# A change to a kernel

A Trainium2 kernel in raw Bass. Each change is traced through the code before it is run; then its result is given, and at the end why.

## The inputs

The reference program's inputs, by name, type and shape:

~~~text
x: float32 [4, 1024, 256]
ctx_1024: float32 [4, 154, 256]
mask_1x1xSxS2_bk0: bool [1, 1, 1024, 154]
L0_xattn_Wq: float32 [256, 256]
L0_xattn_Wk: float32 [256, 256]
L0_xattn_Wv: float32 [256, 256]
L0_xattn_Wo: float32 [256, 256]
L0_xattn_bo: float32 [256]
L0_ffn_weight: float32 [256, 256]
L0_ffn_bias: float32 [256]
~~~

## The kernel

This version passes the check below. Parts that the changes do not touch are left out, as marked.

~~~python
from contextlib import ExitStack
import concourse.bass as bass
from concourse import mybir
ALU = mybir.AluOpType
ACT = mybir.ActivationFunctionType
X = mybir.AxisListType.X
XY = mybir.AxisListType.XY
F32 = mybir.dt.float32
F16 = mybir.dt.float16
BF16 = mybir.dt.bfloat16
F8 = mybir.dt.float8e4
I32 = mybir.dt.int32
U8 = mybir.dt.uint8
RMAX = bass.bass_isa.ReduceOp.max
P = 128
H = 16
DK = 16
NP = H // 2
G = H // 4
T = 4
R = P * T
LW = 32
KR = 97 + H
KM = 97
NEG = -60000.0
EPS = 1e-5
RS = 64.0
SB = 2
MB = 3
ZX = 10
LAG = 3
NU = T * NP
MZ = 15
CH = 5
NC = G * CH
def units(z):
    return range(min(NU, (NU * z + MZ - 1) // MZ), min(NU, (NU * (z + 1) + MZ - 1) // MZ))
def at(k, per, plus=0):
    return k[0] * (2 * per) + (k[1] * per + plus)
# ... lines 40 to 42 left out
def first(k, d=0):
    return isinstance(k[0], int) and 2 * k[0] + k[1] - d < 0
def xattn_ffn(nc, x, ctx, mask, wq, wk, wv, wo, bo, wf, bf, out):
    B, S, D = x.shape
    SK = ctx.shape[1]
    C = D // P
    L = SK - P
    KP = P + LW
    CT = SK // 2
    NB = B * S // R
    VB = H * LW + G * P
    ST = S // R
# ... lines 55 to 59 left out
    k_dram = nc.dram_tensor("k_dram", (2, D, B * KP), F16, kind="Internal").ap()
    s_dram = nc.dram_tensor("s_dram", (H * R,), F32, kind="Internal").ap()
    r_dram = nc.dram_tensor("r_dram", (2, H * R), F16, kind="Internal").ap()
    with ExitStack() as stack:
        def sb(name, shape, dt):
            return stack.enter_context(nc.sbuf_tensor(name, shape, dt))
        def sem(name):
            return stack.enter_context(nc.semaphore(name))
        ident = sb("ident", [P, P], F32)
        ident16 = sb("ident16", [P, P], F16)
        identb = sb("identb", [P, P], BF16)
        ident8 = sb("ident8", [P, P], F8)
        w_t = sb("w_t", [P, 4, C, D], F32)
        wf_t = sb("wf_t", [P, C, D], BF16)
        bo_all = sb("bo_all", [P, D], F32)
        bf_all = sb("bf_all", [P, D], F32)
        half = sb("half", [P, T], F32)
        k_hi = sb("k_hi", [P, C, B, KP], F16)
        k_lo = sb("k_lo", [P, C, B, KP], F16)
        k_all = sb("k_all", [KR, NP, 2, B, KP], F16)
        k_max = sb("k_max", [KR, NP, 2, KP], F16)
        k_now = sb("k_now", [KR, NP, 2, KP], F16)
        v_all = sb("v_all", [P, B, VB], F32)
# ... lines 83 to 85 left out
        col_part = sb("col_part", [P, SK], F32)
        col_keep = sb("col_keep", [P, SK], F32)
        mask_own = sb("mask_own", [P, ST * T, KP], F16)
# ... lines 89 to 94 stand in the diff
        mv_a = sb("mv_a", [P, T, 2], F32)
        ve_a = sb("ve_a", [P, 2, T], F32)
        rs_a = sb("rs_a", [P, 3, T], F32)
        xn = sb("xn", [P, T, D], F32)
# ... lines 99 to 101 left out
        q_st = sb("q_st", [KR, 2, NP, R], F16)
# ... lines 103 to 110 left out
        spread = sb("spread", [2 * H, C, P], F16)
# ... lines 112 to 115 left out
        x1 = sb("x1", [P, T, D], F32)
# ... lines 117 to 120 left out
        xq = sb("xq", [P, T, D], F8)
        xq_t = sb("xq_t", [P, C, R], BF16)
        x1_bf = sb("x1_bf", [P, T, D], F32)
        ff = sb("ff", [P, T, D], F16)
# ... lines 125 to 135 stand in the diff
        spare = o_t[:].rearrange("p a g r -> p (a g r)")
# ... lines 137 to 144 stand in the diff
        bias_in = sem("bias_in")
        x_a_in = [sem("x_a_in0"), sem("x_a_in1")]
# ... lines 147 to 163 stand in the diff
        lna_dve = sem("lna_dve")
        lna_stats = sem("lna_stats")
# ... lines 166 to 171 left out
        qlo_out = sem("qlo_out")
# ... lines 173 to 207 left out
            sem(f"past_{e}") for e in ("sp", "pool", "act", "dve", "pe"))
# ... lines 209 to 211 left out
        def _(sp):
            def load_x_a(k):
                if not first(k, 2):
                    sp.wait_ge(xn_ready, at(k, 1, -1))
                sp.sem_inc(past_sp, 1)
                sp.dma_start(x_a[:, k[1]], x_rows[bass.ds(at(k, 1), 1)].rearrange("s p t c -> p (s t) c")
                             ).then_inc(x_a_in[k[1]], 16)
            def send_q(k):
                sp.wait_ge(qhi_out, at(k, C, C))
                sp.wait_ge(qlo_out, at(k, C, C))
                for n, part in enumerate((q_hi, q_lo)):
                    sp.dma_start(q_dram[k[1], n].rearrange("(c p) r -> p c r", p=P), part[:]).then_inc(q_sent, 16)
            def stack_q(k, half):
                sp.wait_ge(q_sent, at(k, 32, 32))
                if not first(k, 2):
                    sp.sem_inc(past_sp, 1)
                    sp.wait_ge(sc_done, at(k, NC, (half - 3) * NC // 2))
                for n, part in enumerate((0, 0, 1)):
                    sp.dma_start(q_st[32 * n:32 * n + 32, k[1], 4 * half:4 * half + 4],
                                 q_dram[k[1], part].rearrange("(p d) r -> d p r", d=32)[:, 4 * half:4 * half + 4]
                                 ).then_inc(q_stacked[k[1]][half], 16)
# ... lines 233 to 251 left out
            def send_reciprocals(k):
# ... lines 253 to 258 left out
                sp.dma_start(rs_row[:, :], r_dram.rearrange("i (h r) -> (i h) r", r=R)).then_inc(rsrow_in, 16)
# ... lines 260 to 263 left out
            def k_max_for(b, half):
                sp.dma_start(half_of(k_max[:].rearrange("r p s k -> r (p s) k"), half), half_of(keys_of(b), half)
                             ).then_inc(kmax_in[half], 16)
            def k_now_for(b, half):
                sp.dma_start(half_of(k_now[:].rearrange("r p s k -> r (p s) k"), half), half_of(keys_of(b), half)
                             ).then_inc(know_in[half], 16)
            def v_now_for(b, half):
                W = VB // 4
                sp.dma_start(v_now[:].rearrange("p (m n) -> p m n", m=2)[:, :, W * half:W * half + W],
# ... lines 273 to 315 stand in the diff
                j, n, a = ahead(k, -1), ahead(k, 1), ahead(k, 2)
                if more > 1:
                    load_x_a(a)
                if more > 0:
                    stack_q(n, 1)
                if back and k[1] == 0:
                    sp.wait_ge(sc_done, at(k, NC))
# ... lines 323 to 327 left out
                if back and k[1] == 0:
                    sp.wait_ge(pv_done, at(k, G))
# ... lines 330 to 369 left out
        def _(pool):
            pool.sem_inc(y_ready, 1)
            nc.gpsimd.memset(ident[:, :], 0.0).then_inc(pool_const, 1)
            nc.gpsimd.memset(half[:, :], -0.5).then_inc(pool_const, 1)
# ... lines 374 to 392 stand in the diff
                pool.wait_ge(lna_pool, at(k, 3, 1))
                pool.wait_ge(mask_dve, 2)
                nc.gpsimd.tensor_tensor(rs_a[:, 1], rs_a[:, 0], row_keep[:, T * k[1]:T * k[1] + T], ALU.mult
                                        ).then_inc(lna_pool, 1)
                pool.wait_ge(lna_pool, at(k, 3, 2))
                nc.gpsimd.tensor_tensor(rs_a[:, 2], rs_a[:, 1], ve_a[:, 1], ALU.mult).then_inc(lna_pool, 1)
                pool.wait_ge(lna_pool, at(k, 3, 3))
                if not first(k, 1):
                    pool.wait_ge(xt_done, at(k, C))
                pool.sem_inc(past_pool, 1)
                for t in range(T):
                    last = nc.gpsimd.tensor_scalar(xn[:, t], x_a[:, k[1], t], rs_a[:, 1, t:t + 1],
                                                   rs_a[:, 2, t:t + 1], ALU.mult, ALU.add)
                last.then_inc(xn_ready, 1)
# ... lines 407 to 419 left out
            def ln_c(k):
# ... lines 421 to 423 left out
                nc.gpsimd.tensor_tensor(rs_c[:, 0], ve_c[:, 0], half[:, :], ALU.pow).then_inc(lnc_pool, 1)
                pool.wait_ge(lnc_pool, at(k, 2, 1))
                nc.gpsimd.tensor_tensor(rs_c[:, 1], rs_c[:, 0], ve_c[:, 1], ALU.mult).then_inc(lnc_pool, 1)
# ... lines 427 to 431 left out
            def finish(k):
                pool.wait_ge(x1bf_ready, at(k, 1, 1))
                pool.wait_ge(ff_out, at(k, C, C))
                nc.gpsimd.tensor_tensor(y[:, k[1]], x1_bf[:], ff[:], ALU.add).then_inc(y_ready, 1)
                pool.wait_ge(y_ready, at(k, 1, 2))
                pool.sem_inc(past_pool, 1)
                pool.dma_start(out_rows[bass.ds(at(k, 1), 1)].rearrange("s p t c -> p (s t) c"), y[:, k[1]]
                               ).then_inc(stored[k[1]], 16)
# ... lines 440 to 449 stand in the diff
                    ln_a(ahead(k, 2))
                if back > 1:
                    finish(ahead(k, -2))
                if back > 0:
# ... lines 454 to 468 left out
            finish(LAST)
            pool.wait_ge(stored[0], 16 * B)
# ... lines 471 to 488 stand in the diff
                    if not first(k, 1) and c == 0:
                        act.wait_ge(q_done, at(k, C))
                    nc.scalar.activation(xn_t[:, c], ps[:, GP + c], ACT.Copy).then_inc(xt_out, 1)
            def q_high(k, c):
                act.wait_ge(q_done, at(k, C, c + 1))
                if not first(k, 1) and c == 0:
                    act.wait_ge(q_sent, at(k, 32))
                nc.scalar.activation(q_hi[:, c], ps[:, GP + c], ACT.Copy).then_inc(qhi_out, 1)
            def max_transposed(k):
# ... lines 498 to 501 left out
                nc.scalar.activation(m_t[:, :], ps[0:H, MX + NU % MB], ACT.Copy).then_inc(mt_out, 1)
            def exps(k, n):
                g = n // CH
                if n % CH == 0 and (not first(k, 1) or g >= 2):
                    act.wait_ge(pv_done, at(k, G, g - 1))
# ... lines 507 to 509 left out
            def heads_out(k, g):
                act.wait_ge(pv_done, at(k, G, g + 1))
                if g == 0 and not first(k, 2):
                    act.wait_ge(a_in[k[1]], at((k[0], 0), 8 * G))
                    act.wait_ge(sums_sent, at(k, 16, -16))
                nc.scalar.activation(o_t[:, k[1], g], ps[:, OB], ACT.Copy).then_inc(ot_out, 1)
            def quantised_transposed(k):
                for c in range(C):
                    act.wait_ge(xqt_done, at(k, C, c + 1))
                    nc.scalar.activation(xq_t[:, c], ps[:, GP + c], ACT.Copy).then_inc(xqt_out, 1)
            def layer_out(k):
                for u in range(C):
# ... lines 522 to 524 left out
                    nc.scalar.activation(ff[:, 2 * u:2 * u + 2].rearrange("p t c -> p (t c)"), ps[:, GP + u],
                                         ACT.Copy).then_inc(ff_out, 1)
            def quantise(k, t):
                if t == 0:
                    act.wait_ge(lnc_pool, at(k, 2, 2))
# ... lines 530 to 544 stand in the diff
                        quantise(i, z)
                    if z == 5 and back > 1:
                        quantised_transposed(i)
                    if z == 7 and back > 1:
# ... lines 549 to 574 left out
        def _(dve):
# ... lines 576 to 583 left out
            def stats_a(k, t):
                if t == 0:
                    dve.wait_ge(x_a_in[k[1]], at((k[0], 0), 8, 16))
                row_stats(x_a[:, k[1]], st_a, lna_dve, t)
            def moments_a(k):
                row_moments(k, st_a, mv_a, lna_dve)
                if not first(k, 1):
                    dve.wait_ge(lna_pool, at(k, 3))
                nc.vector.tensor_scalar(ve_a[:, 0], mv_a[:, :, 1], EPS, None, ALU.add)
                nc.vector.tensor_scalar(ve_a[:, 1], mv_a[:, :, 0], -1.0, None, ALU.mult
                                        ).then_inc(lna_stats, 1)
            def q_low(k, c):
                dve.wait_ge(qhi_out, at(k, C, c + 1))
                if not first(k, 1) and c == 0:
                    dve.wait_ge(q_sent, at(k, 32))
                nc.vector.tensor_tensor(q_lo[:, c], ps[:, GP + c], q_hi[:, c], ALU.subtract
                                        ).then_inc(qlo_out, 1)
# ... lines 601 to 638 left out
            def moments_c(k):
                row_moments(k, st_c, mv_c, lnc_dve)
                if not first(k, 1):
                    dve.wait_ge(lnc_pool, at(k, 2))
# ... lines 643 to 732 stand in the diff
                        for t in ((0,), (1,), (2, 3))[z - 3]:
                            stats_a(a, t)
                        if z == 5:
                            moments_a(a)
# ... lines 737 to 759 left out
                for t in (2 * u, 2 * u + 1):
                    stats_c(LAST, t)
# ... lines 762 to 814 stand in the diff
                    for t in range(T):
                        last = nc.tensor.transpose(ps[:, GP + c, t * P:t * P + P],
                                                   xn[:, t, c * P:c * P + P], ident[:, :])
                    last.then_inc(xt_done, 1)
# ... lines 819 to 824 stand in the diff
                last.then_inc(q_done, 1)
            def transpose_m(k):
                pe.wait_ge(max_red, at(k, T * NP, T * NP))
                for t in range(T):
                    last = nc.tensor.transpose(ps[0:H, MX + NU % MB, t * P:t * P + P], m_neg[:, t], ident[:, :])
                last.then_inc(mt_done, 1)
            def write_out(own):
                def row_scores(k, u):
                    p, t = u // T, u % T
# ... lines 834 to 840 stand in the diff
                        pe.wait_ge(max_red, at(k, NU, u - 1))
                    elif u >= MB:
                        pe.wait_ge(max_red, at(k, NU, u - MB + 1))
                    dst = ps[:, MX + u % MB, 0:2 * SK]
                    last = nc.tensor.matmul(dst, q_st[0:KM, k[1], p, t * P:t * P + P],
                                            k_max[0:KM, p, :, 0:SK], start=True, stop=not own)
                    if own:
                        last = nc.tensor.matmul(
                            dst, ident16[:, :],
                            mask_own[:, T * k[1] + t, None, 0:SK].to_broadcast([P, 2, SK]),
                            start=False, stop=True)
# ... lines 852 to 857 stand in the diff
                        pe.wait_ge(know_in[n // (NC // 2)], at((k[0], 0), 8, 16))
                    if not first(k, 1) or n >= SB:
                        pe.wait_ge(exp_done, at(k, NC, n - SB + 1))
                    bank = ps[:, SC + n % SB]
                    heads = [(c, 0, P, bank)] if c < 4 else [
                        (j, P, KP, ps[32 * j:32 * j + LW, SC + n % SB]) for j in range(4)]
                    for j, lo, hi, dst in heads:
                        last = nc.tensor.matmul(dst, k_now[:, 2 * g + j // 2, j % 2, lo:hi],
                                                q_st[:, k[1], 2 * g + j // 2], start=True, stop=not own)
                        if own:
                            for t in range(T):
                                last = nc.tensor.matmul(dst[:, t * P:t * P + P],
                                                        mask_own[:, T * k[1] + t, lo:hi], ident16[:, :],
                                                        start=False, stop=t == T - 1)
                    last.then_inc(sc_done, 1)
                def values(k, n):
                    g, c = n // CH, n % CH
                    if c == 0:
                        if not first(k, 1) or g > 0:
                            pe.wait_ge(ot_out, at(k, G, g))
                        if g % 2 == 0:
                            pe.wait_ge(vnow_in[g // 2], at((k[0], 0), 8, 16))
                    pe.wait_ge(exp_done, at(k, NC, n + 1))
                    if c < 4:
                        h = 4 * g + c
                        nc.tensor.matmul(ps[32 * c:32 * c + LW, OB], v_now[:, h * LW:(h + 1) * LW],
                                         p_t[:, g % 2, c], start=True, stop=False)
                    else:
# ... lines 886 to 891 stand in the diff
                    elif not first(k, 1):
                        pe.wait_ge(ff_out, at(k, C))
                    for c in range(C):
                        nc.tensor.matmul(ps[:, GP + c], spread[:, c], rs_row[:, :], start=True, stop=True
                                         ).then_inc(rs_spread, 1)
                def output(k, u):
                    if u == 0:
                        pe.wait_ge(at_ready, at(k, C, C))
                    for t in (2 * u, 2 * u + 1):
                        for c in range(C):
                            last = nc.tensor.matmul(ps[:, GP + u, (t % 2) * D:(t % 2 + 1) * D],
                                                    a_t[:, c, t * P:t * P + P], w_t[:, 3, c, :],
                                                    start=c == 0, stop=c == C - 1)
                    last.then_inc(wo_done, 1)
                def transpose_xq(k):
                    pe.wait_ge(xq_ready, at(k, T, T))
                    pe.sem_inc(past_pe, 1)
                    for c in range(C):
                        for t in range(T):
                            last = nc.tensor.matmul(ps[:, GP + c, t * P:t * P + P], xq[:, t, c * P:c * P + P],
                                                    ident8[:, :], start=True, stop=True)
                        last.then_inc(xqt_done, 1)
                def layer(k):
                    pe.wait_ge(xqt_out, at(k, C, C))
                    for u in range(C):
                        for t in (2 * u, 2 * u + 1):
                            for c in range(C):
                                last = nc.tensor.matmul(ps[:, GP + u, (t % 2) * D:(t % 2 + 1) * D],
# ... lines 920 to 922 left out
                def step(k, more=2, back=2):
                    i, j, n, a = ahead(k, -2), ahead(k, -1), ahead(k, 1), ahead(k, 2)
                    for z in range(NC):
# ... lines 926 to 941 left out
                        if more > 0 and z == MZ:
# ... lines 943 to 948 stand in the diff
                            values(j, NC - LAG + z)
# ... lines 950 to 964 left out
                for u in range(C):
# ... lines 966 to 977 stand in the diff
                write_out(True)
# ... lines 979 to 999 left out
~~~

## The check

Each version is built for the chip and then run in the instruction-level simulator with its race detector on. The run must end, and the outputs must be finite and agree with the reference within bounds. A version can fail by a data race, a semaphore race, a deadlock, NaN or inf, wrong values, a read of memory that it has not written, or a refusal by the build. The simulator fills memory that was never written with NaN and refuses most reads of bytes that still belong to an earlier tile. The race detector takes semaphore waits and drains, with what follows from them, as order. Queue order serves between TensorE's matmuls and transposes, except in the row-tile case below; on another engine it does not order a compute instruction's write after an earlier compute instruction's read, whatever the distance. It also counts as data races, when nothing orders them, two engines on one PSUM bank and 32-partition quadrant, reads included; two matmuls from different row tiles of one tiling mode into one bank and quadrant; and two Pool instructions in which different Q7 cores both read or both write the same 16 partitions, the cores being counted from each operand's start partition. A wait on an engine's compute instruction covers its earlier compute instructions. Most reads of SBUF or PSUM bytes last written under another tensor's name are refused, padding included.

## Change 1, to the kernel above

~~~diff
--- before.py
+++ after.py
@@ -89,6 +89,7 @@
         own_part = sb("own_part", [P, 1], F32)
         own_any = sb("own_any", [P, 1], F32)
         own_flag = sb("own_flag", [1, 1], I32)
+        one_row = sb("one_row", [1, R], F16)
         neg_row = sb("neg_row", [1, KP], F16)
         x_a = sb("x_a", [P, 2, T, D], F32)
         st_a = sb("st_a", [P, T, 6], F32)
@@ -125,11 +126,12 @@
         y = sb("y", [P, 2, T, D], F32)
         raw = p_t[:].rearrange("p a c r -> p (a c r)")
         NW = C * D
-        w_raw = raw[:, 0:5 * NW].rearrange("p (i o n) -> p i o n", i=5, o=C)
-        wf_small = raw[:, 5 * NW:6 * NW].rearrange("p (o n) -> p o n", o=C)
-        wf_big = raw[:, 6 * NW:7 * NW].rearrange("p (o n) -> p o n", o=C)
-        wf_8 = raw[:, 7 * NW:7 * NW + NW // 2].bitcast(F8).rearrange("p (i o n) -> p i o n", i=2, o=C)
-        wf_q = raw[:, 8 * NW:8 * NW + NW // 2].bitcast(BF16).rearrange("p (o n) -> p o n", o=C)
+        w_raw = raw[:, 0:4 * NW].rearrange("p (i o n) -> p i o n", i=4, o=C)
+        x1_flat, bf_flat = (a[:].rearrange("p t c -> p (t c)") for a in (x1, x1_bf))
+        wf_raw, wf_small = (x1_flat[:, i * NW:(i + 1) * NW].rearrange("p (o n) -> p o n", o=C) for i in range(2))
+        wf_big = bf_flat[:, 0:NW].rearrange("p (o n) -> p o n", o=C)
+        wf_8 = bf_flat[:, NW:NW + NW // 2].bitcast(F8).rearrange("p (i o n) -> p i o n", i=2, o=C)
+        wf_q = bf_flat[:, NW + NW // 2:2 * NW].bitcast(BF16).rearrange("p (o n) -> p o n", o=C)
         ctx_in = y[0:CT].rearrange("p a t c -> p (a t) c")
         k_ones = x_c[0:H].rearrange("p a t c -> p (a t c)").bitcast(F16)[:, 0:H * KP].rearrange(
             "p (h k) -> p h k", k=KP)
@@ -137,8 +139,11 @@
         ctx_t = spare[:, 0:C * B * SK].rearrange("p (c k) -> p c k", c=C)
         keep = spare[:, C * B * SK:C * B * SK + ST * T * SK].rearrange("p (t k) -> p t k", k=SK)
         ps = stack.enter_context(nc.psum_tensor("ps", [P, 8, 512], F32))
-        wf_ps = ps[:, 0, 0:C * D // 2].bitcast(BF16)
         SC, OB, MX, GP = 0, SB, SB + 1, SB + 1 + MB
+        wf_ps = ps[:, GP, 0:C * D // 2].bitcast(BF16)
+        v_main = v_all[:, :, 0:H * LW].rearrange("p b (n e) -> p b n e", e=2)
+        v_left = [v_all[32 * j:32 * j + L, :, H * LW:VB].rearrange("p b (g n) -> p b g n", g=G)
+                  [:, :, :, 32 * j:32 * j + 32].rearrange("p b g (n e) -> p b g n e", e=2) for j in range(4)]
         ctx_in_s = sem("ctx_in_s")
         w_in = [sem(f"w_in{i}") for i in range(5)]
         mask_in_s = sem("mask_in_s")
@@ -147,17 +152,30 @@
         x_c_in = [sem("x_c_in0"), sem("x_c_in1")]
         pool_const = sem("pool_const")
         dve_const = sem("dve_const")
-        zeroed = sem("zeroed")
+        one_made = sem("one_made")
+        k_zeroed = sem("k_zeroed")
+        k_ones_made = sem("k_ones_made")
+        v_zeroed = sem("v_zeroed")
+        v_ones = sem("v_ones")
+        spread_made = sem("spread_made")
         q_ones = sem("q_ones")
         pro_pe = sem("pro_pe")
         pro_act = sem("pro_act")
-        k_split = sem("k_split")
+        kt_done = sem("kt_done")
+        khi_out = sem("khi_out")
+        klo_out = sem("klo_out")
+        v_done = sem("v_done")
         v_built = sem("v_built")
+        neg_made = sem("neg_made")
         mask_dve = sem("mask_dve")
         mask_pool = sem("mask_pool")
         wf_dve = sem("wf_dve")
+        wf_done = sem("wf_done")
+        wf_out = sem("wf_out")
         k_sent = sem("k_sent")
+        ones_sent = sem("ones_sent")
         k_built = sem("k_built")
+        kmax_built = sem("kmax_built")
         kmax_in = [sem("kmax_in0"), sem("kmax_in1")]
         know_in = [sem("know_in0"), sem("know_in1")]
         vnow_in = [sem("vnow_in0"), sem("vnow_in1")]
@@ -273,43 +291,55 @@
                              v_all[:].rearrange("p b (m n) -> p (b m) n", m=2)[:, bass.ds(b * 2, 2),
                                                                               W * half:W * half + W]
                              ).then_inc(vnow_in[half], 16)
-            for i, w in ((0, wq), (4, wf)):
-                sp.dma_start(w_raw[:, i], w.rearrange("(o p) n -> p o n", p=P)).then_inc(w_in[i], 16)
-            load_x_a((0, 0))
             sp.dma_start(mask_in[:, :, :].rearrange("p (s t) k -> p s t k", s=ST), mask_rows
                          ).then_inc(mask_in_s, 16)
+            load_x_a((0, 0))
+            sp.dma_start(w_raw[:, 0], wq.rearrange("(o p) n -> p o n", p=P)).then_inc(w_in[0], 16)
             load_x_a((0, 1))
+            sp.wait_ge(one_made, 1)
+            sp.dma_start(q_st[KM - 1:KM].rearrange("c i p r -> c (i p) r"),
+                         one_row[:, None, :].to_broadcast([1, 2 * NP, R])).then_inc(q_ones, 16)
             sp.dma_start(bo_all[:, :], bass.AP(bo.tensor, 0, [[0, P], [1, D]])).then_inc(bias_in, 16)
             sp.dma_start(bf_all[:, :], bass.AP(bf.tensor, 0, [[0, P], [1, D]])).then_inc(bias_in, 16)
-            sp.wait_ge(q_ones, 1)
-            sp.wait_ge(zeroed, 2)
-            sp.wait_ge(k_split, 2 * 2 * C)
+            sp.wait_ge(k_ones_made, 1)
+            sp.wait_ge(k_zeroed, 2)
+            sp.dma_start(k_max[KM:KR].rearrange("r p s k -> r (p s) k"), k_ones).then_inc(ones_sent, 16)
+            for b in range(B):
+                sp.dma_start(k_all[KM:KR, :, :, b].rearrange("r p s k -> r (p s) k"), k_ones).then_inc(ones_sent, 16)
+            sp.wait_ge(khi_out, 2 * C)
+            sp.wait_ge(klo_out, 2 * C)
             for n, part in enumerate((k_hi, k_lo)):
                 sp.dma_start(k_dram[n].rearrange("(c p) k -> p c k", p=P),
                              part[:].rearrange("p c b k -> p c (b k)")).then_inc(k_sent, 16)
-            for b in range(B):
-                sp.dma_start(k_all[KM:KR, :, :, b].rearrange("r p s k -> r (p s) k"), k_ones).then_inc(k_built, 16)
+            send_q((0, 0))
             sp.wait_ge(k_sent, 32)
+            for s in range(2):
+                for n, part in enumerate((0, 1, 0)):
+                    row = 32 * n + DK * s
+                    sp.dma_start(k_max[row:row + DK, :, s],
+                                 k_dram[part].rearrange("(p s d) k -> s d p k", s=2, d=DK)[s][:, :, 0:KP]
+                                 ).then_inc(kmax_built, 16)
+            sp.wait_ge(neg_made, 1)
+            sp.dma_start(k_max[KM - 1:KM].rearrange("r p s k -> r (p s) k"),
+                         bass.AP(neg_row[:].tensor, 0, [[KP, 1], [0, NP * 2], [1, KP]])).then_inc(kmax_built, 16)
+            stack_q((0, 0), 0)
+            stack_q((0, 0), 1)
             for s in range(2):
                 for n, part in enumerate((0, 1, 0)):
                     row = 32 * n + DK * s
                     sp.dma_start(k_all[row:row + DK, :, s].rearrange("r p b k -> r p (b k)"),
                                  k_dram[part].rearrange("(p s d) k -> s d p k", s=2, d=DK)[s]).then_inc(k_built, 16)
-            sp.wait_ge(mask_dve, 6)
-            src = bass.AP(neg_row[:].tensor, 0, [[KP, 1], [0, B * NP * 2], [1, KP]])
-            sp.dma_start(k_all[KM - 1:KM].rearrange("r p s b k -> r (p s b) k"), src).then_inc(k_built, 16)
-            sp.wait_ge(k_built, 16 * (B + 2 * 3 + 1))
-            k_max_for(0, 0)
-            k_max_for(0, 1)
-            send_q((0, 0))
-            stack_q((0, 0), 0)
-            stack_q((0, 0), 1)
+            sp.dma_start(k_all[KM - 1:KM].rearrange("r p s b k -> r (p s b) k"),
+                         bass.AP(neg_row[:].tensor, 0, [[KP, 1], [0, B * NP * 2], [1, KP]])).then_inc(k_built, 16)
+            send_q((0, 1))
+            sp.wait_ge(k_built, 16 * 7)
+            sp.wait_ge(ones_sent, 16 * (1 + B))
             k_now_for(0, 0)
             k_now_for(0, 1)
-            sp.wait_ge(v_built, 1)
+            sp.wait_ge(v_built, 2 + 4)
+            sp.wait_ge(v_ones, 5)
             v_now_for(0, 0)
             v_now_for(0, 1)
-            send_q((0, 1))
             stack_q((0, 1), 0)
             stack_m((0, 0))
             def step(k, more=2, back=True):
@@ -374,19 +404,9 @@
             pool.wait_ge(pool_const, 2)
             nc.gpsimd.affine_select(out=ident[:, :], in_=ident[:, :], compare_op=ALU.not_equal, fill=1.0,
                                     base=0, pattern=[[-1, P]], channel_multiplier=1).then_inc(pool_const, 1)
-            nc.gpsimd.memset(k_all[:].rearrange("r p s b k -> r (p s b k)").bitcast(F32), 0.0
-                             ).then_inc(zeroed, 1)
-            nc.gpsimd.memset(k_ones, 0.0).then_inc(pool_const, 1)
-            pool.wait_ge(pool_const, 4)
-            nc.gpsimd.affine_select(out=k_ones, in_=k_ones, compare_op=ALU.not_equal, fill=1.0, base=0,
-                                    pattern=[[-1, H], [0, KP]], channel_multiplier=1).then_inc(zeroed, 1)
-            nc.gpsimd.memset(spread[:], 0.0).then_inc(pool_const, 1)
-            for part in range(2):
-                pool.wait_ge(pool_const, 5 + part)
-                to = spread[:].rearrange("p c (h d) -> p c h d", d=DK)
-                nc.gpsimd.affine_select(out=to, in_=to, compare_op=ALU.not_equal, fill=1.0 / RS, base=-H * part,
-                                        pattern=[[-8, C], [-1, 8], [0, DK]], channel_multiplier=1
-                                        ).then_inc(pool_const, 1)
+            nc.gpsimd.memset(one_row[:, :], 1.0).then_inc(one_made, 1)
+            for keys in (k_max[:].rearrange("r p s k -> r (p s k)"), k_all[:].rearrange("r p s b k -> r (p s b k)")):
+                nc.gpsimd.memset(keys.bitcast(F32), 0.0).then_inc(k_zeroed, 1)
             def ln_a(k):
                 pool.wait_ge(lna_stats, at(k, 1, 1))
                 nc.gpsimd.tensor_tensor(rs_a[:, 0], ve_a[:, 0], half[:, :], ALU.pow).then_inc(lna_pool, 1)
@@ -440,10 +460,23 @@
             ln_a((0, 0))
             pool.wait_ge(mask_dve, 3)
             nc.gpsimd.partition_all_reduce(col_keep[:, :], col_part[:, :], P, RMAX).then_inc(mask_pool, 1)
+            ln_a((0, 1))
+            nc.gpsimd.memset(v_all[:, :, H * LW:VB], 0.0).then_inc(v_zeroed, 1)
+            nc.gpsimd.memset(v_main[:, :, :, 1], 1.0 / RS).then_inc(v_ones, 1)
+            pool.wait_ge(v_zeroed, 1)
+            pool.wait_ge(v_ones, 1)
+            for j in range(4):
+                nc.gpsimd.memset(v_left[j][:, :, :, :, 1], 1.0 / RS).then_inc(v_ones, 1)
             pool.wait_ge(mask_dve, 5)
             nc.gpsimd.partition_all_reduce(own_any[:, :], own_part[:, :], P, RMAX).then_inc(mask_pool, 1)
-            ln_a((0, 1))
-            pool.wait_ge(k_built, 16 * (B + 2 * 3 + 1))
+            nc.gpsimd.memset(spread[:], 0.0).then_inc(pool_const, 1)
+            for part in range(2):
+                pool.wait_ge(pool_const, 4 + part)
+                to = spread[:].rearrange("p c (h d) -> p c h d", d=DK)
+                nc.gpsimd.affine_select(out=to, in_=to, compare_op=ALU.not_equal, fill=1.0 / RS, base=-H * part,
+                                        pattern=[[-8, C], [-1, 8], [0, DK]], channel_multiplier=1
+                                        ).then_inc(spread_made if part else pool_const, 1)
+            pool.wait_ge(ones_sent, 16 * (1 + B))
             def step(k, more=2, back=2):
                 load_x_c(k)
                 if more > 1:
@@ -471,18 +504,30 @@
             pool.wait_ge(stored[1], 16 * B)
         @block.scalar
         def _(act):
+            act.dma_start(w_raw[:, 1], wk.rearrange("(o p) n -> p o n", p=P)).then_inc(w_in[1], 16)
             act.dma_start(ctx_in, ctx.rearrange("b (u r) c -> r (b u) c", u=2)).then_inc(ctx_in_s, 16)
-            for i, w in ((1, wk), (2, wv), (3, wo)):
+            for i, w in ((2, wv), (3, wo)):
                 act.dma_start(w_raw[:, i], w.rearrange("(o p) n -> p o n", p=P)).then_inc(w_in[i], 16)
+            act.dma_start(wf_raw, wf.rearrange("(o p) n -> p o n", p=P)).then_inc(w_in[4], 16)
             def evacuate(n, dst, src):
                 act.wait_ge(pro_pe, n)
                 nc.scalar.activation(dst, src, ACT.Copy).then_inc(pro_act, 1)
-            for i in range(4):
-                evacuate(i + 1, w_t[:, i].rearrange("p c n -> p (c n)"), ps[:, i])
+            def weight_out(n, i, bank):
+                evacuate(n, w_t[:, i].rearrange("p c n -> p (c n)"), ps[:, bank])
+            act.wait_ge(pool_const, 3)
+            nc.scalar.activation(k_ones, ident[0:H, 0:H, None].to_broadcast([H, H, KP]), ACT.Copy
+                                 ).then_inc(k_ones_made, 1)
+            weight_out(1, 1, 0)
             for n in range(4):
                 c, s = n // 2, n % 2
-                evacuate(5 + n, ctx_t[:, c, s * 2 * SK:(s + 1) * 2 * SK], ps[:, 4 + n, 0:2 * SK])
-            evacuate(15, wf_t[:].rearrange("p c n -> p (c n)"), wf_ps)
+                evacuate(2 + n, ctx_t[:, c, s * 2 * SK:(s + 1) * 2 * SK], ps[:, 1 + n, 0:2 * SK])
+            weight_out(6, 0, 5)
+            for n in range(2 * C):
+                c, s = n // 2, n % 2
+                act.wait_ge(kt_done, n + 1)
+                nc.scalar.activation(k_hi[:, c, 2 * s:2 * s + 2, 0:SK],
+                                     ps[:, n, 0:2 * SK].rearrange("p (b k) -> p b k", b=2), ACT.Copy
+                                     ).then_inc(khi_out, 1)
             def x_transposed(k):
                 for c in range(C):
                     act.wait_ge(xt_done, at(k, C, c + 1))
@@ -530,15 +575,33 @@
                     act.sem_inc(past_act, 1)
                 nc.scalar.activation(xq[:, t], x1[:, t], ACT.Identity, bias=rs_c[:, 1, t:t + 1],
                                      scale=rs_c[:, 0, t:t + 1], saturate=False).then_inc(xq_ready, 1)
-            for k in ((0, 0), (0, 1)):
-                x_transposed(k)
-                for c in range(C):
-                    q_high(k, c)
+            x_transposed((0, 0))
+            weight_out(7, 2, 4)
+            weight_out(8, 3, 5)
+            for c in range(C):
+                q_high((0, 0), c)
+            act.wait_ge(v_done, 1)
+            for s in range(2):
+                nc.scalar.activation(v_main[:, 2 * s:2 * s + 2, :, 0], ps[:, s].rearrange("p (b n) -> p b n", b=2),
+                                     ACT.Copy).then_inc(v_built, 1)
+            act.wait_ge(v_done, 2)
+            act.wait_ge(v_zeroed, 1)
+            for j in range(4):
+                nc.scalar.activation(v_left[j][:, :, :, :, 0],
+                                     ps[32 * j:32 * j + L, 2, 0:D].rearrange("p (b g d) -> p b g d", b=B, g=G),
+                                     ACT.Copy).then_inc(v_built, 1)
+            x_transposed((0, 1))
+            for c in range(C):
+                q_high((0, 1), c)
             max_transposed((0, 0))
             def step(k, more=2, back=2):
                 i, j, n, a = ahead(k, -2), ahead(k, -1), ahead(k, 1), ahead(k, 2)
                 for z in range(NC):
                     exps(k, z)
+                    if z == NC - 1 and back == 0:
+                        act.wait_ge(wf_done, 1)
+                        nc.scalar.activation(wf_t[:].rearrange("p c n -> p (c n)"), wf_ps, ACT.Copy
+                                             ).then_inc(wf_out, 1)
                     if z == 2 and back > 0:
                         heads_out(j, G - 1)
                     if z in (0, 1, 2, 3) and back > 1:
@@ -643,90 +706,72 @@
                 nc.vector.tensor_scalar(ve_c[:, 0], mv_c[:, :, 1], EPS, None, ALU.add)
                 nc.vector.tensor_scalar(ve_c[:, 1], mv_c[:, :, 0], -1.0, None, ALU.mult
                                         ).then_inc(lnc_stats, 1)
-            nc.vector.memset(q_st[KM - 1:KR], 1.0).then_inc(q_ones, 1)
-            nc.vector.memset(v_all[:], 0.0).then_inc(dve_const, 1)
-            nc.vector.memset(mask_own[:], 0.0).then_inc(dve_const, 1)
             nc.vector.memset(k_hi[:, :, :, SK:KP], 0.0)
             nc.vector.memset(k_lo[:, :, :, SK:KP], 0.0)
-            dve.wait_ge(dve_const, 2)
-            v_main = v_all[:, :, 0:H * LW].rearrange("p b (h d e) -> p b h d e", h=H, e=2)
-            nc.vector.memset(v_main[:, :, :, :, 1], 1.0 / RS)
-            for j in range(4):
-                v_left = v_all[32 * j:32 * j + L, :, H * LW:VB].rearrange("p b (g n) -> p b g n", g=G)
-                nc.vector.memset(v_left[:, :, :, 32 * j + 1:32 * j + 32:2], 1.0 / RS)
-            for t in range(T):
-                stats_a((0, 0), t)
-            moments_a((0, 0))
+            nc.vector.memset(mask_own[:, :, SK:KP], 0.0)
             dve.wait_ge(mask_in_s, 16)
             nc.vector.tensor_copy(keep, mask_in[:]).then_inc(mask_dve, 1)
             dve.wait_ge(mask_dve, 1)
             nc.vector.reduce_max(row_keep[:, :], keep, X).then_inc(mask_dve, 1)
+            for t in range(T):
+                stats_a((0, 0), t)
+            moments_a((0, 0))
             nc.vector.reduce_max(col_part[:, :], keep.rearrange("p t k -> p k t"), X).then_inc(mask_dve, 1)
             dve.wait_ge(pool_const, 3)
             nc.vector.tensor_copy(ident16[:, :], ident[:, :]).then_inc(dve_const, 1)
             nc.vector.tensor_copy(identb[:, :], ident[:, :]).then_inc(dve_const, 1)
             nc.vector.tensor_scalar(ident8[:, :], ident[:, :], 1.0, None, ALU.mult, saturate=False
                                     ).then_inc(dve_const, 1)
-            dve.wait_ge(w_in[4], 16)
-            nc.vector.tensor_scalar(wf_small, w_raw[:, 4], 240.0, -240.0, ALU.min, ALU.max)
-            nc.vector.tensor_scalar(wf_big, w_raw[:, 4], 448.0, -448.0, ALU.min, ALU.max).then_inc(wf_dve, 1)
-            dve.wait_ge(wf_dve, 1)
-            nc.vector.tensor_scalar(wf_8[:, 0], wf_small, 1.0, None, ALU.mult, saturate=False)
-            nc.vector.tensor_scalar(wf_8[:, 1], wf_big, 0.5, None, ALU.mult, saturate=False
-                                    ).then_inc(wf_dve, 1)
-            dve.wait_ge(wf_dve, 2)
-            nc.vector.tensor_scalar(wf_big, wf_8[:, 1], 2.0, None, ALU.mult).then_inc(wf_dve, 1)
-            dve.wait_ge(wf_dve, 3)
-            nc.vector.tensor_tensor(wf_big, wf_big, wf_8[:, 0], ALU.subtract)
-            nc.vector.tensor_tensor(wf_small, w_raw[:, 4], w_raw[:, 4], ALU.mult).then_inc(wf_dve, 1)
-            dve.wait_ge(wf_dve, 4)
-            nc.vector.tensor_scalar(wf_small, wf_small, 256.0, None, ALU.is_ge).then_inc(wf_dve, 1)
-            dve.wait_ge(wf_dve, 5)
-            nc.vector.tensor_tensor(wf_small, wf_small, wf_big, ALU.mult).then_inc(wf_dve, 1)
-            dve.wait_ge(wf_dve, 6)
-            nc.vector.tensor_tensor(wf_q, wf_8[:, 0], wf_small, ALU.add).then_inc(wf_dve, 1)
+            for t in range(T):
+                stats_a((0, 1), t)
+            moments_a((0, 1))
             for n in range(2 * C):
                 c, s = n // 2, n % 2
                 hi, lo = (part[:, c, 2 * s:2 * s + 2, 0:SK] for part in (k_hi, k_lo))
-                both = ps[:, n, 0:2 * SK].rearrange("p (b k) -> p b k", b=2)
-                dve.wait_ge(pro_pe, 9 + n)
-                nc.vector.tensor_copy(hi, both).then_inc(k_split, 1)
-                dve.wait_ge(k_split, 2 * n + 1)
-                nc.vector.tensor_tensor(lo, both, hi, ALU.subtract).then_inc(k_split, 1)
+                dve.wait_ge(khi_out, n + 1)
+                nc.vector.tensor_tensor(lo, ps[:, n, 0:2 * SK].rearrange("p (b k) -> p b k", b=2), hi, ALU.subtract
+                                        ).then_inc(klo_out, 1)
             dve.wait_ge(mask_pool, 1)
-            nc.vector.tensor_scalar(neg_row[:, 0:SK], col_keep[0:1, :], -NEG, NEG, ALU.mult, ALU.add)
             nc.vector.memset(neg_row[:, SK:KP], NEG)
+            nc.vector.tensor_scalar(neg_row[:, 0:SK], col_keep[0:1, :], -NEG, NEG, ALU.mult, ALU.add
+                                    ).then_inc(neg_made, 1)
             nc.vector.tensor_tensor(keep, keep, col_keep[:, None, :].to_broadcast([P, ST * T, SK]),
                                     ALU.subtract).then_inc(mask_dve, 1)
             dve.wait_ge(mask_dve, 4)
             nc.vector.tensor_reduce(own_part[:, :], keep, XY, ALU.min, negate=True).then_inc(mask_dve, 1)
             nc.vector.tensor_scalar(mask_own[:, :, 0:SK], keep, -NEG, None, ALU.mult).then_inc(mask_dve, 1)
-            for b in range(B):
-                dve.wait_ge(pro_pe, 13)
-                nc.vector.tensor_copy(v_main[:, b, :, :, 0],
-                                      ps[:, 4 + b // 2, (b % 2) * D:(b % 2 + 1) * D].rearrange("p (h d) -> p h d", d=DK))
-            dve.wait_ge(pro_pe, 14)
-            for b in range(B):
-                for j in range(4):
-                    v_left = v_all[32 * j:32 * j + L, b, H * LW:VB].rearrange("p (g n) -> p g n", g=G)
-                    src = ps[32 * j:32 * j + L, 6 + b // 2, (b % 2) * D:(b % 2 + 1) * D
-                             ].rearrange("p (g j d) -> p g j d", g=G, j=4)
-                    last = nc.vector.tensor_copy(v_left[:, :, 32 * j:32 * j + 32:2], src[:, :, j])
-            last.then_inc(v_built, 1)
+            for c in range(C):
+                q_low((0, 0), c)
             dve.wait_ge(mask_pool, 2)
             nc.vector.tensor_copy(own_flag[:, :], own_any[0:1, :]).then_inc(mask_dve, 1)
-            for t in range(T):
-                stats_a((0, 1), t)
-            moments_a((0, 1))
-            for c in range(C):
-                q_low((0, 0), c)
             for c in range(C):
                 q_low((0, 1), c)
             for u in range(NU):
                 maxima((0, 0), u)
+            def quantise_weight():
+                dve.wait_ge(w_in[4], 16)
+                nc.vector.tensor_scalar(wf_small, wf_raw, 240.0, -240.0, ALU.min, ALU.max)
+                nc.vector.tensor_scalar(wf_big, wf_raw, 448.0, -448.0, ALU.min, ALU.max).then_inc(wf_dve, 1)
+                dve.wait_ge(wf_dve, 1)
+                nc.vector.tensor_scalar(wf_8[:, 0], wf_small, 1.0, None, ALU.mult, saturate=False)
+                nc.vector.tensor_scalar(wf_8[:, 1], wf_big, 0.5, None, ALU.mult, saturate=False
+                                        ).then_inc(wf_dve, 1)
+                dve.wait_ge(wf_dve, 2)
+                nc.vector.tensor_scalar(wf_big, wf_8[:, 1], 2.0, None, ALU.mult).then_inc(wf_dve, 1)
+                dve.wait_ge(wf_dve, 3)
+                nc.vector.tensor_tensor(wf_big, wf_big, wf_8[:, 0], ALU.subtract)
+                nc.vector.tensor_tensor(wf_small, wf_raw, wf_raw, ALU.mult).then_inc(wf_dve, 1)
+                dve.wait_ge(wf_dve, 4)
+                nc.vector.tensor_scalar(wf_small, wf_small, 256.0, None, ALU.is_ge).then_inc(wf_dve, 1)
+                dve.wait_ge(wf_dve, 5)
+                nc.vector.tensor_tensor(wf_small, wf_small, wf_big, ALU.mult).then_inc(wf_dve, 1)
+                dve.wait_ge(wf_dve, 6)
+                nc.vector.tensor_tensor(wf_q, wf_8[:, 0], wf_small, ALU.add).then_inc(wf_dve, 1)
             def step(k, more=2, back=True):
                 j, n, a = ahead(k, -1), ahead(k, 1), ahead(k, 2)
                 for z in range(NC):
+                    if z == MZ and not back:
+                        quantise_weight()
                     for u in units(z) if more > 0 else ():
                         maxima(n, u)
                     if z in (3, 4, 5) and more > 1:
@@ -762,53 +807,29 @@
             moments_c(LAST)
         @block.tensor
         def _(pe):
-            pe.wait_ge(pool_const, 7)
-            for n, i in enumerate((0, 1, 2, 3)):
+            pe.wait_ge(pool_const, 3)
+            def transpose_weight(i, bank):
                 pe.wait_ge(w_in[i], 16)
                 for c in range(C):
                     for o in range(C):
-                        last = nc.tensor.transpose(ps[:, i, c * D + o * P:c * D + o * P + P],
+                        last = nc.tensor.transpose(ps[:, bank, c * D + o * P:c * D + o * P + P],
                                                    w_raw[:, i, o, c * P:c * P + P], ident[:, :])
                 last.then_inc(pro_pe, 1)
+            transpose_weight(1, 0)
             pe.wait_ge(ctx_in_s, 16)
             for n in range(4):
                 c, s = n // 2, n % 2
                 for t in range(4):
-                    last = nc.tensor.transpose(ps[:, 4 + n, t * CT:(t + 1) * CT],
+                    last = nc.tensor.transpose(ps[:, 1 + n, t * CT:(t + 1) * CT],
                                                ctx_in[:, 4 * s + t, c * P:c * P + P], ident[0:CT, 0:CT])
                 last.then_inc(pro_pe, 1)
-            pe.wait_ge(pro_act, 8)
-            for n in range(2 * C):
-                c, s = n // 2, n % 2
-                for i in range(C):
-                    last = nc.tensor.matmul(ps[:, n, 0:2 * SK], w_t[:, 1, i, c * P:c * P + P],
-                                            ctx_t[:, i, s * 2 * SK:(s + 1) * 2 * SK], start=i == 0, stop=i == C - 1)
-                last.then_inc(pro_pe, 1)
-            for b in range(B):
-                for i in range(C):
-                    last = nc.tensor.matmul(ps[:, 4 + b // 2, (b % 2) * D:(b % 2 + 1) * D],
-                                            ctx_t[:, i, b * SK:b * SK + P], w_t[:, 2, i, :],
-                                            start=i == 0, stop=i == C - 1)
-            last.then_inc(pro_pe, 1)
-            for b in range(B):
-                for j in range(4):
-                    for i in range(C):
-                        last = nc.tensor.matmul(ps[32 * j:32 * j + L, 6 + b // 2, (b % 2) * D:(b % 2 + 1) * D],
-                                                ctx_t[:, i, b * SK + P:(b + 1) * SK], w_t[:, 2, i, :],
-                                                start=i == 0, stop=i == C - 1)
-            last.then_inc(pro_pe, 1)
-            pe.wait_ge(wf_dve, 7)
-            pe.wait_ge(dve_const, 5)
-            pe.wait_ge(k_split, 2)
-            for c in range(C):
-                for o in range(C):
-                    last = nc.tensor.transpose(wf_ps[:, c * D + o * P:c * D + o * P + P],
-                                               wf_q[:, o, c * P:c * P + P], identb[:, :])
-            last.then_inc(pro_pe, 1)
+            transpose_weight(0, 5)
             def transpose_x(k):
                 pe.wait_ge(xn_ready, at(k, 1, 1))
                 if not first(k, 4):
                     pe.wait_ge(ff_out, at(k, C, -3 * C))
+                elif not first(k, 3):
+                    pe.wait_ge(wf_out, 1)
                 elif not first(k, 1):
                     pe.wait_ge(qlo_out, at(k, C))
                 for c in range(C):
@@ -819,6 +840,8 @@
             def project_q(k, c):
                 if c == 0:
                     pe.wait_ge(xt_out, at(k, C, C))
+                if c == 0 and first(k, 1):
+                    pe.wait_ge(pro_act, 6)
                 for i in range(C):
                     last = nc.tensor.matmul(ps[:, GP + c], w_t[:, 0, i, c * P:c * P + P], xn_t[:, i],
                                             start=i == 0, stop=i == C - 1)
@@ -834,7 +857,12 @@
                     if u % (NU // 2) == 0:
                         half = u // (NU // 2)
                         pe.wait_ge(q_stacked[k[1]][half], at((k[0], 0), 24, 48))
-                        pe.wait_ge(kmax_in[half], at((k[0], 0), 8, 16))
+                        if first(k, 1):
+                            pe.wait_ge(q_ones, 16)
+                            pe.wait_ge(ones_sent, 16 * (1 + B))
+                            pe.wait_ge(kmax_built, 16 * 7)
+                        elif not first(k, 2):
+                            pe.wait_ge(kmax_in[half], at((k[0], 0), 8))
                     if not first(k, 1) and u == NU % MB:
                         pe.wait_ge(mt_out, at(k, 1))
                     elif not first(k, 1) and u < MB:
@@ -852,6 +880,8 @@
                     last.then_inc(max_done, 1)
                 def scores(k, n):
                     g, c = n // CH, n % CH
+                    if n == 0 and first(k, 1):
+                        pe.wait_ge(v_built, 2 + 4)
                     if n == 0:
                         pe.wait_ge(m_stacked[k[1]], at((k[0], 0), 8, 16))
                     if n % (NC // 2) == 0:
@@ -886,6 +916,8 @@
                         nc.tensor.matmul(ps[:, OB], v_now[:, H * LW + g * P:H * LW + (g + 1) * P],
                                          p_t[:, g % 2, c], start=False, stop=True).then_inc(pv_done, 1)
                 def spread_reciprocals(k, q_last):
+                    if first(k, 1):
+                        pe.wait_ge(spread_made, 1)
                     pe.wait_ge(rsrow_in, at(k, 16, 16))
                     if q_last is not None:
                         pe.wait_ge(qlo_out, at(q_last, C, C))
@@ -943,6 +975,14 @@
                             transpose_m(n)
                         if z in (15, 16) and back > 0:
                             output(j, z - 15)
+                        if z == NC - 1 and back == 0:
+                            pe.wait_ge(wf_dve, 7)
+                            pe.wait_ge(qlo_out, at(a, C, C))
+                            for c in range(C):
+                                for o in range(C):
+                                    last = nc.tensor.transpose(wf_ps[:, c * D + o * P:c * D + o * P + P],
+                                                               wf_q[:, o, c * P:c * P + P], identb[:, :])
+                            last.then_inc(wf_done, 1)
                         if z >= LAG:
                             values(k, z - LAG)
                         elif back > 0:
@@ -966,12 +1006,41 @@
                     output(LAST, u)
                 transpose_xq(LAST)
                 layer(LAST)
-            pe.wait_ge(v_built, 1)
-            pe.wait_ge(pro_act, 9)
-            for k in ((0, 0), (0, 1)):
-                transpose_x(k)
-                for c in range(C):
-                    project_q(k, c)
+            pe.wait_ge(pro_act, 5)
+            for n in range(2 * C):
+                c, s = n // 2, n % 2
+                for i in range(C):
+                    last = nc.tensor.matmul(ps[:, n, 0:2 * SK], w_t[:, 1, i, c * P:c * P + P],
+                                            ctx_t[:, i, s * 2 * SK:(s + 1) * 2 * SK], start=i == 0, stop=i == C - 1)
+                last.then_inc(kt_done, 1)
+            transpose_x((0, 0))
+            transpose_weight(2, 4)
+            pe.wait_ge(pro_act, 6)
+            transpose_weight(3, 5)
+            for c in range(C):
+                project_q((0, 0), c)
+            pe.wait_ge(pro_act, 7)
+            pe.wait_ge(klo_out, 3)
+            for b in range(B):
+                for i in range(C):
+                    last = nc.tensor.matmul(ps[:, b // 2, (b % 2) * D:(b % 2 + 1) * D],
+                                            ctx_t[:, i, b * SK:b * SK + P], w_t[:, 2, i, :],
+                                            start=i == 0, stop=i == C - 1)
+            last.then_inc(v_done, 1)
+            for b in range(B):
+                for j in range(4):
+                    for i in range(C):
+                        wv_j = w_t[:, 2, i, :].rearrange("p (g j d) -> p g j d", g=G, j=4)[:, :, j]
+                        last = nc.tensor.matmul(ps[32 * j:32 * j + L, 2, b * G * DK:(b + 1) * G * DK],
+                                                ctx_t[:, i, b * SK + P:(b + 1) * SK], wv_j,
+                                                start=i == 0, stop=i == C - 1)
+            last.then_inc(v_done, 1)
+            transpose_x((0, 1))
+            for c in range(C):
+                project_q((0, 1), c)
+            pe.wait_ge(dve_const, 3)
+            pe.wait_ge(pro_act, 8)
+            pe.wait_ge(klo_out, 4)
             pe.wait_ge(mask_dve, 7)
             differs = nc.tensor.value_load(own_flag[0:1, 0:1])
             with pe.If(differs > 0):
~~~

### Trace

1. The hunks, in order.
- Adds `one_row` [1, R] F16.
- `w_raw` shrinks to 4 weights; `wf_raw`, `wf_small` move into `x1`; `wf_big`, `wf_8`, `wf_q` into `x1_bf`.
- `wf_ps` moves from bank 0 to GP; adds views `v_main`, `v_left[j]`.
- Semaphores: `zeroed`, `k_split` go; 15 new ones arrive.
- SP: builds `k_max` directly (`kmax_built`, `ones_sent`), fills `q_st` row 96 by DMA.
- Pool start: memsets `one_row`, `k_max`, `k_all`.
- Pool later: `v_all` memsets and `spread`.
- ACT: new DMA order, `k_ones`, `k_hi`.
- ACT: V copies, `wf_t` copy inside step 0.
- DVE: fewer memsets, `k_lo` only, `quantise_weight` at z = 15.
- PE: new bank plan; new waits in `transpose_x`, `project_q`, `row_scores`, `scores`, `spread_reciprocals`; `wf_q` transpose; K and V matmuls moved.

2. Shapes. `w_t[:, i]` fills a 512-word bank, so C·D = 512, C = 2, D = 256. `(b g d)` over 256 columns with 64 per batch gives B = 4. SC = 0, OB = 2, MX = 3, GP = 6, NC = 20. `x1` has 1024 words: two of 512. `x1_bf`: 0:512 `wf_big`; 512:768 is 1024 F8 = 2·2·256; 768:1024 is 512 bf16. All views fit.

3. Prologue banks. PE writes bank 0 (`pro_pe` 1), banks 1–4 (2–5), bank 5 (6). Can a bank be rewritten while it is being read?
- K matmuls into 0–3 follow `pro_act` 5.
- wv into bank 4 follows the same wait; wo into bank 5 follows `pro_act` 6.
- DVE reads bank n after `khi_out` n+1, so after ACT's read.
- V into 0, 1, 2 follows `klo_out` 3 and `pro_act` 7.
- ACT reads 0, 1 after `v_done` 1, and bank 2 after `v_done` 2.
- `row_scores` into 3–5 follows `klo_out` 4 and `pro_act` 8.
- `scores` into 0, 1, and later OB, follow `v_built` 6.
Each rewrite has its wait.

4. Bank 2 holds four groups per quadrant, at columns 64b:64b+64. Each group ends (i = 0, 1) before the next `start` in that quadrant. The Trainium skill, PSUM — Partial Sum Buffer, states that a first matmul clears bits and leaves data, so finished groups survive. Source and destination are both [L, 4, 4, 16], head 4g+j at columns 32j+2d, as before.

5. Semaphore counts. `pool_const`: 1, 2, 3, then 4 (`spread` memset), 5 (part 0); waits are 3, 4, 5. `ones_sent`: 5 DMAs, wait 80. `kmax_built` and `k_built`: 7 DMAs each, wait 112. `v_built`: 2 + 4. `v_ones`: 1 + 4, and the wait for 1 stands before the other four issue. `dve_const`: 3. `kmax_in` loses its prologue increment; the wait becomes 16·k[0] from index 2 on, which matches. `q_sent` reaches 32 before `q_high((0, 1), 0)`, which precedes the next send. No DMA wait is partial.

6. Cycles? Pool's `ln_a((0, 1))` needs `xt_done` 2, which PE gives after `pro_act` 5 and `xn_ready` 1. DVE's `mask_pool` 1 is posted before that `ln_a`. `mask_pool` 2 needs `mask_dve` 5, posted before `q_low((0, 0))`. ACT's `v_zeroed` needs only `ln_a((0, 1))`. `send_q((0, 1))` needs `qlo_out` 4, which needs only the first `send_q` from SP. The printed prologue has no cycle.

7. First writers. `k_max`, `k_all`: zeroed, and SP waits `k_zeroed` 2 before any DMA into them. `k_hi`/`k_lo` pads: DVE memsets, covered by `klo_out` 4. `neg_row`: memset precedes the instruction carrying `neg_made`. `mask_own`: pad plus 0:SK, covered by `mask_dve` 7. `v_all`: columns 0:512 by the e = 0 copies and the e = 1 memset, the rest zeroed. `k_ones` is reloaded over only after `ones_sent` 80. `q_st` rows 97–112 lose their memset; `stack_m` is left out, so its coverage is not judged.

8. The wf path. PE waits `wf_dve` 7 and `qlo_out` at((1, 0), 2, 2) = 6 before writing bank 6. ACT copies after `wf_done`. `transpose_x((1, 1))`: first(k, 4) is true, first(k, 3) is false, so it waits `wf_out` 1. The placement of `spread_reciprocals` and the writers of `x1`, `x1_bf` are left out.

9. ACT against Pool in `v_all`. ACT writes `v_main[..., 0]` after `v_done` 1 only; Pool writes `v_main[:, :, :, 1]` with no order to it. The words alternate and share no byte. The same holds for `v_left`, whose zeroing is ordered by `v_zeroed`. Not a race on bytes.

10. Pool neighbours. The new `nc.gpsimd.memset(v_left[j][:, :, :, :, 1], ...)` starts at partition 32j. Counted from its start, core 0 writes partitions 32–47 for j = 1, 64–79 for j = 2, 96–111 for j = 3. In a 128-partition instruction those belong to cores 2, 4, 6. Is each such neighbour ordered?
- Before: `pool.wait_ge(v_zeroed, 1)` and `pool.wait_ge(v_ones, 1)` cover both full-height memsets and everything earlier.
- Among the four: disjoint partitions, since L ≤ 32.
- After: `pool.wait_ge(mask_dve, 5)`, then `partition_all_reduce(own_any[:, :], own_part[:, :], P, RMAX)`, whose output spans all 128 partitions from 0.

11. Does `mask_dve` 5 follow the `v_left` memsets? DVE's waits up to that increment are `mask_in_s`, `pool_const` 3, `x_a_in`, `lna_pool` 3, `khi_out` 4, `mask_pool` 1 and its own counts. All Pool increments among them precede `ln_a((0, 1))`. `khi_out` comes from ACT before its `v_zeroed` wait. Only SP waits `v_ones` 5. Pool's next covering wait, `pool_const` 4, stands after the reduce. The Trainium skill, GPSIMD Engine Reference, warns that consecutive Pool instructions are no barrier between Q7 cores. So core 0 writing partitions 32–47 in the memset and core 2 writing them in the reduce are unordered. The bytes differ (`v_all`, `own_any`), but the check's Pool rule speaks of partitions, not bytes. The following `memset(spread[:])` covers partitions 0–31 with cores 0, 1, the same as j = 0, and adds nothing.

12. Weighing. Banks, counts, views and first writers close on printed lines, but for what steps 7 and 8 leave open. One pair stays open: the `v_left` memsets for j = 1..3 against the second `partition_all_reduce`. No semaphore path joins them on any schedule, and the pair is met in the prologue, ahead of the unseen step code. The doubt is whether the rule applies to different tensors; if it does not, the version would likely pass, with step 9 the next risk. The forecast is a data race on Pool.

Verdict before the run: it fails with a data race (chance of passing: 36 in 100).

### Result

The version failed with a data race.

~~~text
RaceCondition: Serialization hazard (Pool instruction with Q7 core 0 writing SBUF partitions 32-47 then Pool instruction with Q7 core 2 writing SBUF partitions 32-47): the earlier instruction is Pool instruction #32 and engine Pool is only synchronized with Pool instructions through #30 when the current instruction issues; two Q7 cores both reading, or both writing, the same 16 SBUF partitions at the same time can corrupt data and hang the Pool engine (seen on trn2 hardware). Make the Pool engine wait for the earlier instruction's completion before it issues the current one.
Earlier instruction:
I-552 :  PL Memset out=[dt.float32@v_all_set+131617:[[4096, 26], [1024, 4], [128, 4], [2, 16]]] mode=Const constant=1015021568  update:S[v_ones]++1
Current instruction:
I-556 :  PL PartitionAllReduce wait:S[mask_dve]>=5 out=[dt.float32@own_any_set:[[1, 128], [1, 1]]] in=[dt.float32@own_part_set:[[1, 128], [1, 1]]] isa_opcode=240 verify=True op_name=PartitionAllReduce _channels=128 _reduce_op=ReduceOp.max  update:S[mask_pool]++1
~~~

## Trying a fix

Steps 10 and 11 found it. Address 131617 is 32 * 4096 + 545, so Pool instruction #32 is the `v_left[1]` memset, with core 0 on partitions 32-47. The current `PartitionAllReduce` waits only for `mask_dve` 5, which leaves Pool covered through #30. The pair needs `v_ones` 5.

~~~diff
--- before.py
+++ after.py
@@ -468,4 +468,5 @@
             for j in range(4):
                 nc.gpsimd.memset(v_left[j][:, :, :, :, 1], 1.0 / RS).then_inc(v_ones, 1)
+            pool.wait_ge(v_ones, 5)
             pool.wait_ge(mask_dve, 5)
             nc.gpsimd.partition_all_reduce(own_any[:, :], own_part[:, :], P, RMAX).then_inc(mask_pool, 1)
~~~

`v_ones` gets 1 from the `v_main` memset and 4 from the loop, so 5 covers j = 1, 2 and 3 before the reduce issues. Pool waits only on instructions already issued, so no cycle arises, and SP's own wait for 5 is unchanged. The risk is a fault that the early stop hid: the interleaved writes of ACT and Pool into `v_all`, or `x1`, `x1_bf` and bank GP in the left-out step lines. A pass is more likely than not. Chance of passing: 75 in 100.

The patched version passed the check.

The run confirms the forecast: the data race is gone and nothing later in the check fails, though the patched version was not run on a chip. `pool.wait_ge(v_ones, 5)` is a real order and cures the fault. It gives up the overlap of the `v_left` memsets with the second `partition_all_reduce`, and keeps the rest of the change.

## Why change 1 failed

The deciding rule comes from the check and the message: two Pool instructions in which different Q7 cores both read or both write the same 16 partitions need a covering wait or an explicit drain between them, whatever the tensors, the cores being counted from each operand's start partition.

The reduce stands in the passing kernel too. There DVE wrote `v_left`, and no printed Pool operand started above partition 0.

The message reports corruption and Pool hangs on trn2. Harm on a chip is not run.

The trace in hindsight. Steps 10 and 11 decided it and named the reported pair. The doubt in step 12 is settled: the rule holds across `v_all` and `own_any`.

Step 5 leaves `pool.wait_ge(pool_const, 2)` out of its list of `pool_const` waits. Step 6 is too narrow in "needs only the first `send_q` from SP": `qlo_out` 4 also needs the loads of the mask, `wq` and `x` that SP issues earlier, which makes no cycle.

Steps 7 and 8 left open what stands on left-out lines (`stack_m`, the placement of `spread_reciprocals`, the writers of `x1` and `x1_bf`). The patched version keeps those lines and step 9's interleaved words, and the check accepts them.

To carry over. When a change adds or moves a Pool instruction, map cores to partitions from each operand's start. Find the Pool instructions before and after it, full height or not, in which a different core reads the same 16 partitions that it reads, or writes the same 16 that it writes. Each such pair needs a Pool wait that covers the earlier one's completion, or an explicit Pool drain, before the later one issues, even when they touch other tensors.
